# A change to a kernel

A Trainium2 kernel in Tile for eight cores. Each change is traced through the code before it is run; then its result is given, and at the end why.

## The inputs

From the reference program:

~~~python
kernel_name = 'mk_early_fusion_d1_tok_img768_r4_27a20b'
~~~

The reference program's inputs, by name, type and shape, before any split over the cores:

~~~text
x: bfloat16 [16, 3, 112, 112]
txt: bfloat16 [16, 128, 192]
L0_tok_W: bfloat16 [768, 192]
L0_tok_b: bfloat16 [192]
L0_tok_cls_token: bfloat16 [1, 1, 192]
L0_attn_w_qkv: bfloat16 [576, 192]
L0_attn_b_qkv: bfloat16 [576]
L0_attn_w_out: bfloat16 [192, 192]
L0_attn_b_out: bfloat16 [192]
L0_ffn_router_w: bfloat16 [8, 192]
L0_ffn_probe_w: bfloat16 [24, 192]
L0_ffn_router_emb: bfloat16 [8, 24]
L0_ffn_fatigue: bfloat16 [8]
L0_ffn_energy: bfloat16 [8]
L0_ffn_w_fast1: bfloat16 [8, 192, 768]
L0_ffn_w_slow1: bfloat16 [8, 192, 768]
L0_ffn_h_fast1: bfloat16 [8, 192, 768]
L0_ffn_m_gate1: bfloat16 [8]
L0_ffn_b1: bfloat16 [8, 768]
L0_ffn_w_fast2: bfloat16 [8, 768, 192]
L0_ffn_w_slow2: bfloat16 [8, 768, 192]
L0_ffn_h_fast2: bfloat16 [8, 768, 192]
L0_ffn_m_gate2: bfloat16 [8]
L0_ffn_b2: bfloat16 [8, 192]
~~~

## The kernel

This version passes the check below.

~~~python
import itertools
from concourse import bass, mybir
from concourse.libnrt import PhysicalAddress
from concourse.masks import make_identity
from concourse.replica_groups import get_dma_mask_from_physical, logical_to_physical_core_id
F32 = mybir.dt.float32
BF = mybir.dt.bfloat16
FH = mybir.dt.float16
U32 = mybir.dt.uint32
I32 = mybir.dt.int32
ET = mybir.EngineType
AF = mybir.ActivationFunctionType
ALU = mybir.AluOpType
AX = mybir.AxisListType
ALL = ("core_a", "core_b", "hbm")
GROUPS = [list(range(8))]
E_DIM = 192
NH = 12
def input_shard_spec():
    spec = {"x": (ALL, None, None, None), "txt": (ALL, None, None)}
    for n in ("w_fast1", "w_slow1", "h_fast1", "w_fast2", "w_slow2", "h_fast2"):
        spec["L0_ffn_" + n] = (ALL, None, None)
    spec["L0_ffn_m_gate1"] = (ALL,)
    spec["L0_ffn_m_gate2"] = (ALL,)
    spec["L0_ffn_b1"] = (ALL, None)
    return spec
def kernel(tc, ins, outs):
    nc = tc.nc
    out = outs[0]
    V, S, P, T, SY = nc.vector, nc.scalar, nc.gpsimd, nc.tensor, nc.sync
    g = lambda n: ins["L0_ffn_" + n]
    KP = lambda a: 96 + a
    seg = lambda ap: ap.rearrange("p (s c) -> p s c", c=206)[:, :, 0:178]
    with (
        tc.sbuf_pool(name="sb", bufs=1) as sb,
        tc.sbuf_pool(name="hp", bufs=1) as hp,
    ):
        def ld(eng, shape, src, name):
            t = sb.tile(shape, BF, name=name)
            eng.dma_start(out=t[:], in_=src)
            return t
        tile = lambda shape, dt, name: sb.tile(shape, dt, name=name)
        xs = tile([48, 157, 16], BF, "xs")
        h0t = tile([128, 2, E_DIM], BF, "h0t")
        wtok = tile([48, 16, E_DIM], BF, "wtok")
        wqkv = tile([72, 8, E_DIM], BF, "wqkv")
        wout = tile([96, 2, E_DIM + 1], BF, "wout")
        tokb = tile([1, E_DIM], BF, "tokb")
        clsv = tile([1, E_DIM], BF, "clsv")
        brow = tile([97, 576], BF, "brow")
        enf = tile([1, 16], BF, "enf")
        wf1, hf1, ws1 = [tile([97, 2, 768], BF, n) for n in ("wf1", "hf1", "ws1")]
        wf2, hf2, ws2 = [tile([128, 6, E_DIM], BF, n) for n in ("wf2", "hf2", "ws2")]
        rw = tile([8, E_DIM], BF, "rw")
        pw = tile([24, E_DIM], BF, "pw")
        emb = tile([8, 24], BF, "emb")
        b2 = tile([8, E_DIM], BF, "b2")
        mg = tile([128, 2], BF, "mg")
        mg32 = tile([128, 2], F32, "mg32")
        ident = tile([128, 128], FH, "ident")
        identb = tile([128, 128], BF, "identb")
        identp = tile([128, 128], FH, "identp")
        indp = tile([1, 128], BF, "indp")
        indc = tile([1, 128], BF, "indc")
        nhalf = tile([128, 3], F32, "nhalf")
        w1m = tile([128, 2, 768], BF, "w1m")
        w2m = tile([128, 6, E_DIM], BF, "w2m")
        w1all = tile([128, 8, 2, 768], BF, "w1all")
        w2all = tile([128, 8, 6, E_DIM], BF, "w2all")
        xT = tile([97, 2, 412], FH, "xT")
        h0T = tile([96, 2, 3, 128], FH, "h0T")
        oT = tile([97, 2, 3, 128], FH, "oT")
        qT = tile([128, 3, 412], FH, "qT")
        kT = tile([128, 3, 412], FH, "kT")
        qa = tile([128, 3, 384], FH, "qa")
        wqT = tile([97, 2, 2, NH, 32], FH, "wqT")
        wvT = tile([97, 2, E_DIM], FH, "wvT")
        woT = tile([97, 2, E_DIM], FH, "woT")
        msp = tile([128, 3, 3, 4, 32], FH, "msp")
        vT = tile([128, 2, NH, 17], FH, "vT")
        vP = tile([128, 2, NH, 17], FH, "vP")
        pT02 = tile([128, NH, 2, 178], FH, "pT02")
        pT1 = tile([128, NH, 206], FH, "pT1")
        pf02 = pT02[:].rearrange("p h i q -> p (h i q)")
        iot = tile([128, 3, 8], F32, "iot")
        iotf = tile([128, 768], FH, "iotf")
        ones = tile([128, 128], BF, "ones")
        tri = tile([128, 128], BF, "tri")
        x2b = tile([128, 3, 256], BF, "x2b")
        ysb2 = [tile([128, 2, 512], BF, f"yb{i}") for i in range(2)]
        ysort = tile([128, 2, 1080], BF, "ysort")
        evp = tile([64, 8, 2, E_DIM], BF, "evp")
        evt = tile([128, 8, 2, E_DIM], BF, "evt")
        wrN = tile([96, 2, 40], FH, "wrN")
        wz = tile([97, 2, 40], FH, "wz")
        bias = tile([128, 8], F32, "bias")
        h0q = tile([128, E_DIM], FH, "h0q")
        xw = xs[:, 1:157, :].rearrange("p (i t) x -> p i (t x)", i=2)[:, :, 0:784].rearrange("p i (h w) -> p i h w", h=7)
        def ld(eng, t, src):
            eng.dma_start(out=t, in_=src)
        def loads():
            V.memset(xs[:, 0:1, :], 0.0)
            V.memset(xs[:, 50:79, :], 0.0)
            for s in range(2):
                ld(P, h0t[64 * s : 64 * s + 64, :, :], ins["txt"].rearrange("i (p s) e -> s p i e", s=2)[s])
            ld(S, wtok[:], ins["L0_tok_W"].rearrange("(p x) e -> p x e", p=48))
            for c in range(3):
                for i in range(2):
                    ld((SY, P if c == 2 else S)[i], xw[16 * c : 16 * c + 16, i],
                       ins["x"][i, c, :, :].rearrange("(hp py) w -> py hp w", py=16))
            ld(SY, wqkv[:], ins["L0_attn_w_qkv"].rearrange("(p t) e -> p t e", t=8))
            ld(SY, brow[96:97, 0:576], ins["L0_attn_b_qkv"][:].unsqueeze(0))
            for t, n in ((wf1, "w_fast1"), (hf1, "h_fast1"), (ws1, "w_slow1")):
                ld(SY, t[0:96, :, :], g(n)[0, :, :].rearrange("(p a) f -> p a f", a=2))
            ld(SY, wf1[96:97, 1, :], g("b1")[:, :])
            for t, n in ((wf2, "w_fast2"), (hf2, "h_fast2"), (ws2, "w_slow2")):
                ld(SY, t[:], g(n)[0, :, :].rearrange("(p m) c -> p m c", m=6))
            ld(SY, wout[:, :, 0:E_DIM], ins["L0_attn_w_out"].rearrange("(p t) e -> p t e", t=2))
            ld(SY, wout[:, :, E_DIM : E_DIM + 1], ins["L0_attn_b_out"].rearrange("(p t) -> p t", t=2).unsqueeze(2))
            ld(SY, rw[:], g("router_w")[:, :])
            ld(SY, pw[:], g("probe_w")[:, :])
            ld(SY, emb[:], g("router_emb")[:, :])
            ld(SY, b2[:], g("b2")[:, :])
            ld(SY, enf[:, 0:8], g("energy")[:].unsqueeze(0))
            ld(SY, enf[:, 8:16], g("fatigue")[:].unsqueeze(0))
        def constants():
            make_identity(nc, ident[:])
            ld(P, tokb[:], ins["L0_tok_b"][:].unsqueeze(0))
            ld(P, clsv[:], ins["L0_tok_cls_token"][0, :, :])
            for i in range(2):
                ld(P, mg[:, i : i + 1], g(f"m_gate{i + 1}")[:].unsqueeze(0).to_broadcast([128, 1]))
            P.memset(nhalf[:], -0.5)
            P.memset(indp[:], 0.0)
            P.memset(indp[:, 1:50], 1.0)
            P.memset(indp[:, 79:128], 1.0)
            P.memset(indc[:], 0.0)
            P.memset(indc[:, 0:1], 1.0)
            P.memset(indc[:, 78:79], 1.0)
            P.memset(ones[:], 1.0)
            V.memset(msp[:], 0.0)
            V.tensor_copy(identb[:], ident[:])
            V.memset(wqT[:], 0.0)
            V.memset(wqT[96:97, 1, 1, :, 16:17], 1.0)
            V.memset(xT[96:97, :, :], 1.0)
            V.memset(kT[:, :, 178:206], 0.0)
            V.memset(qT[:, :, 178:206], 0.0)
        def constants2():
            P.memset(vT[:, :, :, 16:17], 1.0)
            P.memset(vP[:], 0.0)
            P.memset(vP[0:50, 0, :, 16:17], 1.0)
            P.memset(vP[64:128, 1, :, 16:17], 1.0)
            P.memset(pT1[:, :, 0:14], 1.0)
            P.memset(pT1[:, :, 192:206], 1.0)
            P.iota(iot[:], pattern=[[0, 3], [1, 8]], base=0, channel_multiplier=0, allow_small_or_imprecise_dtypes=True)
            P.iota(iotf[:], pattern=[[1, 768]], base=1, channel_multiplier=0, allow_small_or_imprecise_dtypes=True)
            P.memset(w1m[96:128, 0, :], 0.0)
            P.memset(w1m[96:128, 1, :], 0.0)
            P.memset(t1[96:97, 1, :], 0.0)
            P.affine_select(out=tri[:], in_=ones[:], compare_op=ALU.is_ge, fill=0.0, base=0, pattern=[[1, 128]], channel_multiplier=-1)
        t1 = ws1
        t2 = ws2
        fl = lambda t: t.rearrange("p m c -> p (m c)")
        def scale2():
            S.activation(fl(t2[:]), fl(ws2[:]), AF.Copy, scale=mg32[:, 1:2])
        def add1():
            V.tensor_tensor(out=fl(wf1[0:96]), in0=fl(wf1[0:96]), in1=fl(hf1[0:96]), op=ALU.add)
        def scale1():
            V.tensor_scalar(out=fl(t1[0:96]), in0=fl(ws1[0:96]), scalar1=mg32[0:96, 0:1], scalar2=None, op0=ALU.mult)
        def merge1(a):
            src = lambda t: t[0 : 96 + a, a, :].rearrange("p (k m) -> p m k", m=6)
            P.tensor_tensor(out=w1m[0 : 96 + a, a, :].rearrange("p (m k) -> p m k", m=6), in0=src(t1), in1=src(wf1), op=ALU.add)
        def add2():
            P.tensor_tensor(out=fl(wf2[:]), in0=fl(wf2[:]), in1=fl(hf2[:]), op=ALU.add)
        def spread():
            with tc.collective(replica_groups=GROUPS, shared_outs=[w1all[:], w2all[:]], sems=2) as cc:
                s1, s2 = cc.sems
                def cast(dst, src, sem):
                    return cc.remote_dma_broadcast_einops(
                        dst[:].rearrange("p r a f -> p r (a f)"), fl(src[:]), remote_sem=sem, repeat="R p f -> S p R f")
                i1 = cast(w1all, w1m, s1)
                late_memsets()
                P.tensor_tensor(out=fl(w2m[:]), in0=fl(wf2[:]), in1=fl(t2[:]), op=ALU.add)
                i2 = cast(w2all, w2m, s2)
                cc.wait_inc(s1, i1, acquire=[w1all[:]])
                cc.wait_inc(s2, i2, acquire=[w2all[:]])
        def late_memsets():
            P.tensor_copy(identp[:].rearrange("k (s p) -> k s p", s=2), ident[:].rearrange("k (p s) -> k s p", s=2))
            P.memset(x2b[:, :, 96:128], 0.0)
            P.memset(x2b[:, :, 224:256], 0.0)
            P.memset(x2b[:, :, 224:225], 1.0)
            for i in range(2):
                P.memset(ysb2[i][:, :, 0:356], 0.0)
            P.memset(ysort[:, :, 712:768], 0.0)
            P.memset(oT[96:97, :, :, :], 1.0)
        h0p = sb.tile([128, E_DIM], F32, name="h0p")
        h0 = [h0t[:, 0, :], h0p[:], h0t[:, 1, :]]
        def ln_stats(src, name):
            st = hp.tile([128, 6], F32, name=f"st{name}")
            V.bn_stats(out=st[:], in_=src)
            mv = hp.tile([128, 2], F32, name=f"mv{name}")
            V.bn_aggr(out=mv[:], in_=st[:])
            ve = hp.tile([128, 1], F32, name=f"ve{name}")
            V.tensor_scalar(out=ve[:], in0=mv[:, 1:2], scalar1=1e-5, scalar2=None, op0=ALU.add)
            rs = hp.tile([128, 1], F32, name=f"rs{name}")
            P.tensor_tensor(out=rs[:], in0=ve[:], in1=nhalf[:, 0:1], op=ALU.pow)
            return mv, rs
        def ln_norm(src, st, name):
            xn = hp.tile([128, E_DIM], FH, name=f"xn{name}")
            V.tensor_scalar(out=xn[:], in0=src, scalar1=st[0][:, 0:1], scalar2=st[1][:], op0=ALU.subtract, op1=ALU.mult)
            return xn
        with tc.psum_pool(name="psB", bufs=3) as psB:
            ring = itertools.cycle(range(3))
            sct = lambda dt=F32, shape=None: psB.tile(shape or [128, 4, 256], dt, name=f"sc{next(ring)}", bufs=1)
            ring2 = itertools.cycle(range(2))
            smt = lambda dt, shape: psB.tile(shape, dt, name=f"so{next(ring2)}", bufs=1)
            def untranspose(pt, xn):
                for a in range(2):
                    T.transpose(pt[:, a, :], xn[:, 96 * a : 96 * a + 96], ident[:])
            with tc.manual_schedule(engines={ET.PE, ET.DVE, ET.Activation, ET.Pool, ET.SP}):
                loads()
                constants()
                idle = smt(F32, [128, 512])
                for i in range(10):
                    T.matmul(idle[:], lhsT=msp[:, 0, 0, :, :].rearrange("p j d -> p (j d)"),
                             rhs=msp[:].rearrange("p t g j d -> p (t g j d)")[:, 0:512], start=True, stop=True)
                sa = [ln_stats(h0[t], f"a{t}") for t in (0, 2)]
                xn0 = ln_norm(h0[0], sa[0], "a0")
                xn2 = ln_norm(h0[2], sa[1], "a2")
                pe_ = smt(F32, [128, 512])
                pe = pe_[:, 0:E_DIM]
                for x in range(16):
                    T.matmul(pe, lhsT=xs[:, 0:128, x], rhs=wtok[:, x, :], start=(x == 0), stop=False)
                T.matmul(pe, lhsT=indp[:], rhs=tokb[:], start=False, stop=False)
                T.matmul(pe, lhsT=indc[:], rhs=clsv[:], start=False, stop=True)
                s1 = ln_stats(pe, "a1")
                S.copy(h0p[:], pe)
                constants2()
                pt0 = smt(FH, [96, 2, 128])
                untranspose(pt0, xn0)
                V.tensor_copy(xT[0:96, :, 0:128], pt0[:])
                pwq = sct(BF, [96, 2, 1024])
                for a in range(2):
                    for t in range(8):
                        T.transpose(pwq[:, a, 72 * t : 72 * t + 72], wqkv[:, t, 96 * a : 96 * a + 96], identb[0:72, 0:72])
                pt2 = sct(FH, [96, 2, 128])
                untranspose(pt2, xn2)
                wsrc = lambda a, k: pwq[:, a, 0:576].rearrange("e (t p) -> e t p", p=72)[:, :, 24 * k : 24 * k + 24]
                wsrch = lambda a, k: wsrc(a, k).rearrange("e t (h y) -> e h y t", y=2)
                wdst = lambda a, k: wqT[0:96, a, k, :, 0:16].rearrange("e h (y t) -> e h y t", y=2)
                for a in range(2):
                    S.mul(wdst(a, 0), wsrch(a, 0), 0.25)
                S.mul(wqT[96:97, 1, 0, :, 0:16], brow[96:97, 0:192].rearrange("p (h d) -> p h d", h=NH), 0.25)
                S.copy(xT[0:96, :, 256:384], pt2[:])
                for a in range(2):
                    V.tensor_copy(wdst(a, 1), wsrch(a, 1))
                V.tensor_copy(wqT[96:97, 1, 1, :, 0:16], brow[96:97, 192:384].rearrange("p (h d) -> p h d", h=NH))
                xn1 = ln_norm(h0p[:], s1, "a1")
                pt1 = smt(FH, [96, 2, 128])
                untranspose(pt1, xn1)
                S.copy(xT[0:96, :, 128:256], pt1[:])
                pval = sct()[:, 0, 0:1]
                T.matmul(pval, lhsT=indp[:], rhs=ones[0:1, 0:1], start=True, stop=False)
                T.matmul(pval, lhsT=indc[:], rhs=ones[0:1, 0:1], start=False, stop=True)
                def raw_transpose(t):
                    src, i_, dt = (h0q[:], ident, FH) if t == 1 else (h0[t], identb, BF)
                    pt = smt(dt, [96, 2, 128])
                    for c in range(2):
                        T.transpose(pt[:, c, :], src[:, c::2], i_[:])
                    S.copy(h0T[:, :, t, :], pt[:])
                V.tensor_copy(mg32[:], mg[:])
                padv = hp.tile([128, 1], F32, name="padv")
                V.tensor_scalar(out=padv[:], in0=pval, scalar1=99.0, scalar2=-99.0, op0=ALU.mult, op1=ALU.add)
                V.tensor_scalar(out=iot[:, 1, :], in0=iot[:, 1, :], scalar1=padv[:], scalar2=None, op0=ALU.add)
                def project(gq):
                    for qk in (1, 0):
                        pp = smt(F32, [128, 512])
                        for a in range(2):
                            T.matmul(pp[:, 0:356], lhsT=wqT[0 : KP(a), a, qk, 4 * gq : 4 * gq + 4, :], rhs=seg(xT[0 : KP(a), a, :]), start=(a == 0), stop=(a == 1))
                        (V.tensor_copy if gq == 2 or gq + qk == 0 else S.copy)(seg((qT, kT)[qk][:, gq, :]), pp[:, 0:356].rearrange("p (s c) -> p s c", s=2))
                def values():
                    pv = sct()
                    for t in range(3):
                        for a in range(2):
                            T.matmul(pv[:, t, 0:192], lhsT=xT[0 : KP(a), a, 128 * t : 128 * t + 128], rhs=wvT[0 : KP(a), a, :], start=(a == 0), stop=(a == 1))
                    pvv = pv[:, :, 0:192].rearrange("p t (h d) -> p t h d", h=NH)
                    S.copy(vT[:, :, :, 0:16], pvv[:, 0:3:2])
                    S.copy(vP[0:50, 0, :, 0:16], pvv[0:50, 1])
                    S.copy(vP[64:128, 1, :, 0:16], pvv[64:128, 1])
                    V.memset(vP[64:78, 1, :, :], 0.0)
                def scores(ps, kind, gq, jp, lhs, rhs, w):
                    for i in range(2):
                        for jj in range(2):
                            j = 2 * jp + jj
                            if kind == "T":
                                c0, m, off, slot = 256 * i, 128, 0, i
                            else:
                                c0, m, off, slot = 128 + 64 * i, 64, 64 * i, 0
                            T.matmul(ps[off : off + m, 2 * jj + slot, 0:178],
                                     lhsT=lhs[32 * j : 32 * j + 32, gq, c0 : c0 + m],
                                     rhs=rhs[32 * j : 32 * j + 32, gq, 206 * i : 206 * i + 178],
                                     start=True, stop=True, tile_position=(32 * j, off))
                def maxes(gq, kind, jp):
                    ps = sct()
                    scores(ps, kind, gq, jp, qT, kT, 0)
                    js = slice(2 * jp, 2 * jp + 2)
                    pv = ps[:].rearrange("p (j t) c -> p j t c", j=2)
                    if kind == "T":
                        V.tensor_reduce(out=msp[:, 0::2, gq, js, 16].rearrange("p t j -> p j t"), in_=pv[:, :, :, 0:178], axis=AX.X, op=ALU.max, negate=True)
                    else:
                        V.tensor_reduce(out=msp[:, 1, gq, js, 16], in_=pv[:, :, 0, 0:178], axis=AX.X, op=ALU.max, negate=True)
                def fold(gq):
                    pm = smt(F32, [128, 512]) if gq < 2 else sct(F32, [128, 1024])
                    T.matmul(pm[:, 0:384], lhsT=ident[:], rhs=qT[:, gq, 0:384], start=True, stop=False)
                    for t in range(3):
                        T.matmul(pm[:, 128 * t : 128 * t + 128], lhsT=msp[:, t, gq, :, :].rearrange("p j d -> p (j d)"), rhs=ident[:], start=False, stop=(t == 2))
                    S.copy(qa[:, gq, :], pm[:, 0:384])
                def exps(gq, kind, jp):
                    ps = sct()
                    scores(ps, kind, gq, jp, kT, qa, 1)
                    pv = ps[:].rearrange("p (j t) c -> p j t c", j=2)
                    h = 4 * gq + 2 * jp
                    if kind == "T":
                        S.activation(pT02[:, h : h + 2, :, :], pv[:, :, :, 0:178], AF.Exp)
                    else:
                        S.activation(pT1[:, h : h + 2, 14:192], pv[:, :, 0, 0:178], AF.Exp)
                def av(gq, ts):
                    for t in ts:
                        for h in range(4 * gq, 4 * gq + 4):
                            hs = slice(17 * h, 17 * h + 17)
                            for i in (t // 2,) if t != 1 else (0, 1):
                                if t != 1:
                                    o_, w, q = po02[:, i, hs], 128, 50 * i
                                else:
                                    o_, w, q = po1[64 * i : 64 * i + 64, hs], 64, (-14 if i else 128)
                                c0 = (2 * h + i) * 178 + q
                                T.matmul(o_, lhsT=pf02[:, c0 : c0 + w], rhs=vT[:, i, h, :], start=True, stop=False)
                                T.matmul(o_, lhsT=pT1[:, h, 14 + q : 14 + q + w], rhs=vP[:, i, h, :], start=False, stop=True)
                sq = hp.tile([8, 24], F32, name="sq")
                nsq = hp.tile([8, 2], F32, name="nsq")
                rn = hp.tile([8, 1], F32, name="rn")
                ef = hp.tile([1, 8], F32, name="ef")
                efh = hp.tile([1, 8], FH, name="efh")
                def router_norm():
                    V.tensor_tensor(out=sq[:], in0=emb[:], in1=emb[:], op=ALU.mult)
                    V.tensor_reduce(out=nsq[:, 0:1], in_=sq[:], axis=AX.X, op=ALU.add)
                    V.tensor_scalar(out=nsq[:, 1:2], in0=nsq[:, 0:1], scalar1=1e-24, scalar2=None, op0=ALU.max)
                    P.tensor_tensor(out=rn[:], in0=nsq[:, 1:2], in1=nhalf[0:8, 0:1], op=ALU.pow)
                gn = hp.tile([8, 1], F32, name="gn")
                rwb = hp.tile([8, E_DIM], F32, name="rwb")
                rwc = hp.tile([8, E_DIM], FH, name="rwc")
                pwc = hp.tile([24, E_DIM], FH, name="pwc")
                embu = hp.tile([8, 24], FH, name="embu")
                ebT = hp.tile([24, 8], FH, name="ebT")
                cm = hp.tile([24, 2], F32, name="cm")
                def router_rows():
                    V.tensor_tensor(out=gn[:], in0=nsq[:, 0:1], in1=rn[:], op=ALU.mult)
                    V.tensor_reduce(out=cm[:, 0:1], in_=pw[:], axis=AX.X, op=ALU.add)
                    V.tensor_scalar(out=gn[:], in0=gn[:], scalar1=0.02 / E_DIM, scalar2=0.02 / E_DIM, op0=ALU.mult, op1=ALU.add)
                    V.tensor_scalar(out=cm[:, 0:1], in0=cm[:, 0:1], scalar1=-1.0 / E_DIM, scalar2=None, op0=ALU.mult)
                    V.tensor_scalar(out=rwb[:], in0=rw[:], scalar1=gn[:], scalar2=None, op0=ALU.add)
                    V.tensor_scalar(out=pwc[:], in0=pw[:], scalar1=cm[:, 0:1], scalar2=None, op0=ALU.add)
                    V.tensor_reduce(out=cm[0:8, 1:2], in_=rwb[:], axis=AX.X, op=ALU.add)
                    V.tensor_scalar(out=embu[:], in0=emb[:], scalar1=rn[:], scalar2=0.02, op0=ALU.mult, op1=ALU.mult)
                    V.tensor_scalar(out=cm[0:8, 1:2], in0=cm[0:8, 1:2], scalar1=-1.0 / E_DIM, scalar2=None, op0=ALU.mult)
                    V.tensor_tensor(out=ef[:], in0=enf[:, 0:8], in1=enf[:, 8:16], op=ALU.subtract)
                    V.tensor_scalar(out=rwc[:], in0=rwb[:], scalar1=cm[0:8, 1:2], scalar2=None, op0=ALU.add)
                    V.tensor_scalar(out=efh[:], in0=ef[:], scalar1=0.1, scalar2=None, op0=ALU.mult)
                def out_weights():
                    pw_ = smt(BF, [97, 2, 192])
                    for t in range(2):
                        for a in range(2):
                            T.transpose(pw_[0 : KP(a), t, 96 * a : 96 * a + 96], wout[:, t, 96 * a : 96 * a + KP(a)], identb[0:96, 0:96])
                    for a in range(2):
                        S.copy(woT[0 : KP(a), a, :].rearrange("e (f t) -> e t f", t=2), pw_[0 : KP(a), :, 96 * a : 96 * a + 96])
                def router_cols():
                    T.matmul(po1[0:24, 256:264], lhsT=embu[:], rhs=ident[0:8, 0:8], start=True, stop=True)
                    for t in range(2):
                        T.matmul(po1[0:96, 272 + 40 * t : 280 + 40 * t], lhsT=rwc[:, t::2], rhs=ident[0:8, 0:8], start=True, stop=True)
                        T.matmul(po1[0:96, 288 + 40 * t : 312 + 40 * t], lhsT=pwc[:, t::2], rhs=ident[0:24, 0:24], start=True, stop=True)
                    V.tensor_copy(ebT[:], po1[0:24, 256:264])
                    src = po1[0:96, 272:352].rearrange("p (t f) -> p t f", t=2)
                    V.tensor_copy(wrN[:, :, 0:8], src[:, :, 0:8])
                    V.tensor_copy(wrN[:, :, 16:40], src[:, :, 16:40])
                def router_out():
                    for t in range(2):
                        T.matmul(po1[0:96, 352 + 8 * t : 360 + 8 * t], lhsT=pwc[:, t::2], rhs=ebT[:], start=True, stop=True)
                    T.matmul(po1[:, 368:376], lhsT=ones[0:1, :], rhs=efh[:], start=True, stop=True)
                    V.tensor_copy(wrN[:, :, 8:16], po1[0:96, 352:368].rearrange("p (t f) -> p t f", t=2))
                    V.tensor_copy(bias[:], po1[:, 368:376])
                def router_through():
                    for a in range(2):
                        o_ = po1[0 : KP(a), 416 + 48 * a : 456 + 48 * a]
                        for t in range(2):
                            T.matmul(o_, lhsT=wout[:, t, 96 * a : 96 * a + KP(a)], rhs=wrN[:, t, :], start=(t == 0), stop=(t == 1))
                    for a in range(2):
                        V.tensor_copy(wz[0 : KP(a), a, :], po1[0 : KP(a), 416 + 48 * a : 456 + 48 * a])
                units = [("T", 0), ("T", 1), ("P", 0), ("P", 1)]
                project(0)
                for a in range(2):
                    S.copy(wvT[0:96, a, :].rearrange("e (p t) -> e p t", t=8), wsrc(a, 2).rearrange("e t p -> e p t"))
                S.copy(wvT[96:97, 1, :], brow[96:97, 384:576])
                def M(gq, n):
                    maxes(gq, *units[n])
                def E(gq, n):
                    exps(gq, *units[n])
                M(0, 0)
                M(0, 1)
                project(1)
                scale2()
                S.copy(h0q[:], h0p[:])
                add2()
                M(0, 2)
                raw_transpose(0)
                M(0, 3)
                raw_transpose(2)
                add1()
                M(1, 0)
                scale1()
                merge1(0)
                merge1(1)
                router_norm()
                spread()
                values()
                fold(0)
                project(2)
                M(1, 1)
                E(0, 0)
                raw_transpose(1)
                M(1, 2)
                E(0, 1)
                M(1, 3)
                E(0, 2)
                E(0, 3)
                M(2, 0)
                fold(1)
                M(2, 1)
                E(1, 0)
                out_weights()
                M(2, 2)
                E(1, 1)
                M(2, 3)
                E(1, 2)
                E(1, 3)
                fold(2)
                router_rows()
                po1 = psB.tile([128, 512], F32, name="so0", bufs=1)
                po02 = psB.tile([128, 2, 256], F32, name="so1", bufs=1)
                av(0, (0, 2))
                E(2, 0)
                E(2, 1)
                av(0, (1,))
                router_cols()
                E(2, 2)
                av(1, (0, 2))
                router_out()
                E(2, 3)
                av(1, (1,))
                router_through()
                po = [po02[:, 0, 0:204], po1[:, 0:204], po02[:, 1, 0:204]]
                po = [p.rearrange("p (h d) -> p h d", h=NH) for p in po]
                z = [po1[:, 256 + 64 * t : 296 + 64 * t] for t in range(3)]
                acc = tile([128, 3, E_DIM], F32, "acc")
                acc16 = tile([128, E_DIM], FH, "acc16")
                ons = [hp.tile([128, NH, 16], FH, name=f"on{t}") for t in range(3)]
                mv2 = [hp.tile([128, 2], F32, name=f"mvb{t}") for t in range(3)]
                lg = hp.tile([128, 3, 8], F32, name="lg")
                mx = hp.tile([128, 3, 8], F32, name="mx")
                mi = hp.tile([128, 3, 8], U32, name="mi")
                pq = hp.tile([128, 3, 24], F32, name="pq")
                ns = hp.tile([128, 3], F32, name="ns")
                vg = hp.tile([128, 3, 2], F32, name="vg")
                rr = hp.tile([128, 3, 2], F32, name="rr")
                def s_attend(t):
                    av(2, (t,))
                rcs = [hp.tile([128, NH, 1], F32, name=f"rc{t}") for t in range(3)]
                def s_rec(t):
                    V.reciprocal(out=rcs[t][:], in_=po[t][:, :, 16:17])
                def s_norm(t):
                    V.tensor_tensor(out=ons[t][:], in0=po[t][:, :, 0:16], in1=rcs[t][:].to_broadcast([128, NH, 16]), op=ALU.mult)
                def s_turn(t):
                    pt = sct(FH, [96, 2, 128])
                    untranspose(pt, ons[t][:].rearrange("p h d -> p (h d)"))
                    S.copy(oT[0:96, :, t, :], pt[:])
                def s_proj(t):
                    pj = sct(F32, [128, 1024])[:, 0:E_DIM]
                    for a in range(2):
                        T.matmul(pj, lhsT=oT[0 : KP(a), a, t, :], rhs=woT[0 : KP(a), a, :], start=(a == 0), stop=(a == 1))
                    for c in range(2):
                        T.matmul(z[t], lhsT=h0T[:, c, t, :], rhs=wrN[:, c, :], start=(c == 0), stop=False)
                    for a in range(2):
                        T.matmul(z[t], lhsT=oT[0 : KP(a), a, t, :], rhs=wz[0 : KP(a), a, :], start=False, stop=(a == 1))
                    V.tensor_tensor(out=acc[:, t, :], in0=pj, in1=h0[t], op=ALU.add)
                    S.activation(pq[:, t, :], z[t][:, 16:40], AF.Square, accum_out=ns[:, t : t + 1])
                def s_stat(t):
                    st = hp.tile([128, 6], F32, name=f"stb{t}")
                    V.bn_stats(out=st[:], in_=acc[:, t, :])
                    return st
                sts = {}
                def s_stat1(t):
                    sts[t] = s_stat(t)
                def s_stat2(t):
                    V.bn_aggr(out=mv2[t][:], in_=sts[t][:])
                def s_guard1(t):
                    V.tensor_scalar(out=vg[:, t, 0:1], in0=mv2[t][:, 1:2], scalar1=1e-5, scalar2=None, op0=ALU.add)
                def s_guard2(t):
                    V.scalar_tensor_tensor(out=vg[:, t, 1:2], in0=vg[:, t, 0:1], scalar=1e-24, in1=ns[:, t : t + 1], op0=ALU.mult, op1=ALU.max)
                def s_log1(t):
                    V.scalar_tensor_tensor(out=lg[:, t, :], in0=z[t][:, 0:8], scalar=rr[:, t, 0:1], in1=bias[:], op0=ALU.mult, op1=ALU.add)
                def s_log2(t):
                    V.scalar_tensor_tensor(out=lg[:, t, :], in0=z[t][:, 8:16], scalar=rr[:, t, 1:2], in1=lg[:, t, :], op0=ALU.mult, op1=ALU.add)
                def s_max(t):
                    V.max(out=mx[:, t, :], in_=lg[:, t, :])
                def s_idx(t):
                    V.max_index(out=mi[:, t, :], in_max=mx[:, t, :], in_values=lg[:, t, :])
                def normed(t):
                    V.tensor_scalar(out=x2b[:, t, :].rearrange("p (a c) -> p a c", a=2)[:, :, 0:96], in0=acc[:, t, :].rearrange("p (c a) -> p a c", a=2),
                                    scalar1=mv2[t][:, 0:1], scalar2=rr[:, t, 0:1], op0=ALU.subtract, op1=ALU.mult)
                order = (0, 2, 1)
                for t in order:
                    s_attend(t)
                s_rec(0)
                s_rec(2)
                s_norm(0)
                s_norm(2)
                s_rec(1)
                s_norm(1)
                def s_pow(ts):
                    n = len(range(3)[ts])
                    P.tensor_tensor(out=rr[:, ts, :], in0=vg[:, ts, :], in1=nhalf[:, 0:n].unsqueeze(2).to_broadcast([128, n, 2]), op=ALU.pow)
                for t in order:
                    s_turn(t)
                s_proj(0)
                s_proj(2)
                for step in (s_stat1, s_stat2, s_guard1, s_guard2):
                    step(0)
                    step(2)
                s_pow(slice(0, 3, 2))
                s_proj(1)
                for step in (s_stat1, s_stat2, s_guard1, s_guard2):
                    step(1)
                s_pow(slice(1, 2))
                for step in (s_log1, s_log2, s_max, s_idx):
                    step(0)
                    step(2)
                s_log1(1)
                normed(0)
                s_log2(1)
                normed(2)
                s_max(1)
                s_idx(1)
                P.tensor_copy(acc16[:], acc[:, 1, :])
                P.memset(evp[0:1, 0, 0, 0:2], 0.0)
                P.memset(evt[0:1, 0, 0, 0:2], 0.0)
                mm = hp.tile([128, 3, 2, 2, 8], BF, name="mm")
                iob = iot[:].unsqueeze(2).to_broadcast([128, 3, 2, 8])
                mib = mi[:, :, 0:2].unsqueeze(3).to_broadcast([128, 3, 2, 8])
                V.tensor_tensor(out=mm[:, :, :, 0, :], in0=iob, in1=mib, op=ALU.is_equal)
                V.tensor_tensor(out=mm[:, :, :, 1, :], in0=iob, in1=mib, op=ALU.is_gt)
                normed(1)
                pcnt = po02[:].rearrange("p a f -> p (a f)")
                ptot = pcnt[:, 0:16].rearrange("p (k e) -> p k e", k=2)
                prk = pcnt[:, 256:280].rearrange("p (k e) -> p k e", k=3)
                for t in range(3):
                    for j in range(2):
                        T.matmul(ptot, lhsT=ones[:], rhs=mm[:, t, j, :, :], start=(t + j == 0), stop=(t + j == 3))
                for t in range(3):
                    seq = [(tri, t, j) for j in range(2)] + [(ones, u, j) for u in range(t) for j in range(2)]
                    for n, (w, u, j) in enumerate(seq):
                        T.matmul(prk[:, t, :], lhsT=w[:], rhs=mm[:, u, j, 0, :], start=(n == 0), stop=(n == len(seq) - 1))
                cnt = hp.tile([1, 16], I32, name="cnt")
                msum = hp.tile([128, 3, 8], F32, name="msum")
                V.tensor_tensor(out=msum[:], in0=mm[:, :, 0, 0, :], in1=mm[:, :, 1, 0, :], op=ALU.add)
                V.tensor_scalar(out=cnt[:, 0:8], in0=ptot[0:1, 0, :], scalar1=1.0, scalar2=None, op0=ALU.max)
                V.tensor_copy(cnt[:, 8:16], ptot[0:1, 1, :])
                rk = sb.tile([128, 3, 8], F32, name="rk")
                V.tensor_tensor(out=rk[:], in0=prk, in1=msum[:], op=ALU.mult)
                offs = sb.tile([128, 1, 8], F32, name="offs")
                V.tensor_copy(offs[:], ptot[:, 1:2, :])
        why = "counts are clamped to 1..356 and offsets to 0..712 by construction"
        NMAX = 356
        gs = [sb.tile([128, 3, NMAX], BF, name=f"gs{i}") for i in range(3)]
        xg = [sb.tile([128, 2, 512], BF, name=f"xg{i}") for i in range(3)]
        hr = [sb.tile([128, 2, 512], BF, name=f"hr{i}") for i in range(3)]
        hx = [sb.tile([128, 6, 512], BF, name=f"hx{i}") for i in range(2)]
        gp = sb.tile([128, 3, 2, 768], FH, name="gp")
        gpa = sb.tile([128, 3, 768], FH, name="gpa")
        gpT = sb.tile([128, 6, 384], FH, name="gpT")
        with tc.psum_pool(name="psD", bufs=4) as psD:
            sh = lambda ap, eng, e: ap.shape_from_register(eng.shape_register(e))
            def onehot(e):
                for t in range(3):
                    V.tensor_scalar(out=gs[e % 3][:, t, :], in0=iotf[:, 0:NMAX], scalar1=rk[:, t, e : e + 1], scalar2=None, op0=ALU.is_equal)
            def warm(ps, n):
                for i in range(n):
                    T.matmul(ps, lhsT=ident[:], rhs=iotf[:, 0:512], start=True, stop=True)
            def gather(e):
                px = psD.tile([128, 2, 512], F32, name="pp")
                warm(px[:, 0, :], 1 if e else 0)
                for a in range(2):
                    for t in range(3):
                        T.matmul(sh(px[:, a, 0:NMAX], T, e), lhsT=x2b[:, t, 128 * a : 128 * a + 128], rhs=sh(gs[e % 3][:, t, :], T, e), start=(t == 0), stop=(t == 2))
                S.activation(sh(xg[e % 3][:, :, 0:NMAX], S, e), sh(px[:, :, 0:NMAX], S, e), AF.Copy)
            def fc1(e, mps):
                for mp in mps:
                    ph = psD.tile([128, 2, 512], F32, name="pp")
                    for mi_ in range(2):
                        m = 2 * mp + mi_
                        for a in range(2):
                            T.matmul(sh(ph[:, mi_, 0:NMAX], T, e), lhsT=w1all[:, e, a, 128 * m : 128 * m + 128], rhs=sh(xg[e % 3][:, a, 0:NMAX], T, e), start=(a == 0), stop=(a == 1))
                    r = hr[mp]
                    if e < 5 and mp > 0:
                        S.activation(sh(r[:, :, 0:NMAX], S, e), sh(ph[:, :, 0:NMAX], S, e), AF.Relu)
                    else:
                        V.tensor_scalar(out=sh(r[:, :, 0:NMAX], V, e), in0=sh(ph[:, :, 0:NMAX], V, e), scalar1=0.0, scalar2=None, op0=ALU.max)
                    S.activation(sh(hx[e % 2][:, 2 * mp : 2 * mp + 2, 0:NMAX], S, e), sh(r[:, :, 0:NMAX], S, e), AF.Square)
            def fc2(e):
                py = psD.tile([128, 2, 512], F32, name="pp")
                for a in range(2):
                    for m in range(6):
                        T.matmul(sh(py[:, a, 0:NMAX], T, e), lhsT=w2all[:, e, m, 64 * a : 64 * a + 128], rhs=sh(hx[e % 2][:, m, 0:NMAX], T, e), start=(m == 0), stop=(m == 5))
                if e < 4:
                    S.activation(sh(ysb2[e % 2][:, :, 0:NMAX], S, e), sh(py[:, :, 0:NMAX], S, e), AF.Copy)
                else:
                    V.tensor_scalar(out=sh(ysb2[e % 2][:, :, 0:NMAX], V, e), in0=sh(py[:, :, 0:NMAX], V, e), scalar1=1.0, scalar2=None, op0=ALU.mult)
                (V if e == 7 else P).tensor_copy(ysort[:, :, bass.ds(orr[e], NMAX)], ysb2[e % 2][:, :, 0:NMAX])
            turn = [ident[:], identp[:], ident[:]]
            def scat(k):
                pt = psD.tile([128, 2, 512], F32, name="pp")
                for t in range(3):
                    T.matmul(pt[:, 0, 128 * t : 128 * t + 128], lhsT=gpa[:, t, 128 * k : 128 * k + 128], rhs=turn[t], start=True, stop=True)
                S.copy(gpT[:, k, :], pt[:, 0, 0:384])
            def load_counts(et, eng, dims):
                _, nr = nc.values_load_multi_w_load_instructions(cnt[0:1, 0:8], engines=[et], min_val=1, max_val=NMAX, skip_runtime_bounds_check_because=why)
                for e in range(0, 8, 4):
                    eng.move_shape([eng.shape_register(e + i) for i in range(4)], [[(1, nr[e + i])] + dims for i in range(4)])
            sink = sb.tile([128, 1], F32, name="sink")
            slot = sb.tile([128, 3, 2], F32, name="slot")
            g12 = sb.tile([128, 3, 2, 1], F32, name="g12")
            gT = sb.tile([8, 3, 128], BF, name="gT")
            def slots():
                rko = hp.tile([128, 3, 1, 8], F32, name="rko")
                V.tensor_tensor(out=rko[:, :, 0, :], in0=rk[:], in1=offs[:].to_broadcast([128, 3, 8]), op=ALU.add)
                rks = hp.tile([128, 3, 2, 8], F32, name="rks")
                V.tensor_tensor(out=rks[:], in0=mm[:, :, :, 0, :], in1=rko[:].to_broadcast([128, 3, 2, 8]), op=ALU.mult)
                d = hp.tile([128, 3, 1], F32, name="d")
                V.tensor_tensor(out=d[:], in0=mx[:, :, 1:2], in1=mx[:, :, 0:1], op=ALU.subtract)
                V.tensor_reduce(out=slot[:], in_=rks[:], axis=AX.X, op=ALU.add)
                ex = hp.tile([128, 3, 1], F32, name="ex")
                S.activation(ex[:], d[:], AF.Exp)
                return ex
            def gating(ex):
                d = hp.tile([128, 3, 1], F32, name="d1")
                V.tensor_scalar(out=d[:], in0=ex[:], scalar1=1.0, scalar2=None, op0=ALU.add)
                V.reciprocal(out=g12[:, :, 0, :], in_=d[:])
                V.tensor_tensor(out=g12[:, :, 1, :], in0=g12[:, :, 0, :], in1=ex[:], op=ALU.mult)
            def bias_gates():
                gm = hp.tile([128, 3, 2, 8], F32, name="gm")
                V.tensor_tensor(out=gm[:], in0=mm[:, :, :, 0, :], in1=g12[:].to_broadcast([128, 3, 2, 8]), op=ALU.mult)
                gb = hp.tile([128, 3, 8], BF, name="gb")
                V.tensor_tensor(out=gb[:], in0=gm[:, :, 0, :], in1=gm[:, :, 1, :], op=ALU.add)
                return gb
            def bias_transpose(gb):
                pg = psD.tile([8, 3, 128], F32, name="pp")
                for t in range(3):
                    T.matmul(pg[:, t, :], lhsT=gb[:, t, :], rhs=turn[t], start=True, stop=True)
                S.copy(gT[:], pg[:])
            def weights(t):
                for j in range(2):
                    V.tensor_scalar(out=gp[:, t, j, :], in0=iotf[:], scalar1=slot[:, t, j : j + 1], scalar2=g12[:, t, j, :], op0=ALU.is_equal, op1=ALU.mult)
                P.tensor_tensor(out=gpa[:, t, :], in0=gp[:, t, 0, :], in1=gp[:, t, 1, :], op=ALU.add)
            with tc.manual_schedule(engines={ET.PE, ET.DVE, ET.Activation}):
                load_counts(ET.PE, T, [])
                load_counts(ET.Activation, S, [(512, 2)])
                onehot(0)
                gather(0)
                onehot(1)
                load_counts(ET.DVE, V, [(512, 2)])
                _, orr = nc.values_load_multi_w_load_instructions(cnt[0:1, 8:16], engines=[ET.Pool, ET.DVE], min_val=0, max_val=712, skip_runtime_bounds_check_because=why)
                gather(1)
                onehot(2)
                for e in range(8):
                    fc1(e, (0, 1, 2))
                    if e < 6:
                        gather(e + 2)
                    if e > 0:
                        fc2(e - 1)
                    if e < 5:
                        onehot(e + 3)
                    if e == 0:
                        ex = slots()
                    if e == 1:
                        gating(ex)
                    if 1 < e < 5:
                        weights(e - 2)
                    if e == 4:
                        gb = bias_gates()
                    if e == 5:
                        bias_transpose(gb)
                    if e > 4:
                        scat(2 * (e - 5))
                        scat(2 * (e - 5) + 1)
                fc2(7)
                pa = [psD.tile([128, 2, 512], F32, name="pp") for i in range(2)]
                po = [pa[0][:, 0, 0:192], pa[0][:, 1, 0:192], pa[1][:, 0, 0:192]]
                warm(pa[1][:, 1, :], 2)
                for t in (1, 2, 0):
                    T.matmul(po[t], lhsT=gT[:, t, :], rhs=b2[:], start=True, stop=False)
                T.matmul(po[1], lhsT=identp[:], rhs=acc16[:], start=False, stop=False)
                V.tensor_copy(sink[:], pa[1][:, 1, 0:1])
            yk = sb.tile([128, 6, E_DIM], BF, name="yk")
            with tc.manual_schedule(engines={ET.PE, ET.DVE, ET.Activation}):
                def untr(k2):
                    for j in range(2):
                        ks = slice(128 * (2 * k2 + j), 128 * (2 * k2 + j) + 128)
                        T.matmul(pts[k2][:, 192 * j : 192 * j + 128], lhsT=ysort[:, 0, ks], rhs=identb[:], start=True, stop=True)
                        T.matmul(pts[k2][:, 192 * j + 128 : 192 * j + 192], lhsT=ysort[:, 1, ks], rhs=identb[:, 64:128], start=True, stop=True)
                    (V.tensor_copy if k2 == 1 else S.copy)(yk[:, 2 * k2 : 2 * k2 + 2, :], pts[k2][:, 0:384])
                pts = [psD.tile([128, 2, 512], F32, name="pp")[:, 0, :] for i in range(2)] + [pa[1][:, 1, :]]
                for k2 in range(3):
                    untr(k2)
                ysb = [sb.tile([128, E_DIM], BF, name=f"ysb{t}") for t in range(3)]
                for t in (1, 2, 0):
                    for k in range(6):
                        T.matmul(po[t], lhsT=gpT[:, k, 128 * t : 128 * t + 128], rhs=yk[:, k, :], start=False, stop=(k == 5))
                    if t == 1:
                        V.tensor_copy(ysb[t][:], po[t])
                    else:
                        V.tensor_tensor(out=ysb[t][:], in0=po[t], in1=acc[:, t, :], op=ALU.add)
        with tc.collective(replica_groups=GROUPS, shared_outs=[evp[:], evt[:]], sems=3) as cc:
            of = out.rearrange("(r i) n c -> i r (n c)", i=2)
            for arm in tc.SwitchCoreId([ET.Pool, ET.SP, ET.Activation], n=128):
                rank = arm.logical % 8
                phys = [logical_to_physical_core_id(arm.logical - rank + r) for r in range(8)]
                dst = PhysicalAddress.from_phys(phys[0])
                to = dict(pid=dst.pnc, routing_id=dst.rid, dma_engine_mask=get_dma_mask_from_physical(phys[rank], phys[0]))
                for s in range(2):
                    cc.remote_dma(evp[:, rank, s, :], ysb[1][64 * s : 64 * s + 64, :], remote_sem=cc.sems[0], **to)
                for i in (1, 0):
                    for s in range(2):
                        cc.remote_dma(evt[64 * i : 64 * i + 64, rank, s, :], ysb[2 * i][64 * s : 64 * s + 64, :], remote_sem=cc.sems[1 + i], **to)
                if rank == 0:
                    total = sum(get_dma_mask_from_physical(phys[r], phys[0]).bit_count() for r in range(8))
                    cc.wait_inc(cc.sems[0], 2 * total, acquire=[evp[:]])
                    for i, eng in ((0, SY), (1, S)):
                        eng.dma_start(out=of[i, :, 0 : 50 * E_DIM].rearrange("r (p f) -> p r f", f=2 * E_DIM), in_=evp[39 * i : 39 * i + 25, :, :, :].rearrange("p r s c -> p r (s c)"))
                    for i, eng in ((1, SY), (0, S)):
                        cc.wait_inc(cc.sems[1 + i], 2 * total, acquire=[evt[64 * i : 64 * i + 64]])
                        eng.dma_start(out=of[i, :, 50 * E_DIM : 178 * E_DIM].rearrange("r (p f) -> p r f", f=2 * E_DIM),
                                      in_=evt[64 * i : 64 * i + 64, :, :, :].rearrange("p r s c -> p r (s c)"))
~~~

## The check

Each version is built for the chip and then run in the instruction-level simulator with its race detector on. The run must end, and the outputs must be finite and agree with the reference within bounds. A version can fail by a data race, a semaphore race, a deadlock, NaN or inf, wrong values, a read of memory that it has not written, or a refusal by the build. The simulator fills memory that was never written with NaN and refuses most reads of bytes that still belong to an earlier tile. Tile gives a tile its slot at its first write; tiles of one tag take their slots in the order in which the code first writes them, while other ready work may be reordered; a deadlock over slots is found when the kernel is built.

## Change 1, to the kernel above

~~~diff
--- before.py
+++ after.py
@@ -613,16 +613,24 @@
                     else:
                         V.tensor_scalar(out=sh(r[:, :, 0:NMAX], V, e), in0=sh(ph[:, :, 0:NMAX], V, e), scalar1=0.0, scalar2=None, op0=ALU.max)
                     S.activation(sh(hx[e % 2][:, 2 * mp : 2 * mp + 2, 0:NMAX], S, e), sh(r[:, :, 0:NMAX], S, e), AF.Square)
-            def fc2(e):
+            def fc2(e, orr):
                 py = psD.tile([128, 2, 512], F32, name="pp")
-                for a in range(2):
-                    for m in range(6):
+                order = [(a, m) for a in range(2) for m in range(6)] if e < 7 else [(a, m) for m in range(6) for a in range(2)]
+                for a, m in order:
+                    if e == 7 and m == 0:
+                        T.matmul(py[:, a, 0:NMAX], lhsT=w2all[:, e, m, 64 * a : 64 * a + 128], rhs=hx[e % 2][:, m, 0:NMAX], start=True, stop=False)
+                    else:
                         T.matmul(sh(py[:, a, 0:NMAX], T, e), lhsT=w2all[:, e, m, 64 * a : 64 * a + 128], rhs=sh(hx[e % 2][:, m, 0:NMAX], T, e), start=(m == 0), stop=(m == 5))
+                if e == 7:
+                    V.tensor_copy(ysort[:, 0, bass.ds(orr[7], NMAX)], py[:, 0, 0:NMAX])
+                    S.copy(ysort[:, 1, bass.ds(orr[7], NMAX)], py[:, 1, 0:NMAX])
+                    V.memset(ysort[:, :, 712:768], 0.0)
+                    return
                 if e < 4:
                     S.activation(sh(ysb2[e % 2][:, :, 0:NMAX], S, e), sh(py[:, :, 0:NMAX], S, e), AF.Copy)
                 else:
                     V.tensor_scalar(out=sh(ysb2[e % 2][:, :, 0:NMAX], V, e), in0=sh(py[:, :, 0:NMAX], V, e), scalar1=1.0, scalar2=None, op0=ALU.mult)
-                (V if e == 7 else P).tensor_copy(ysort[:, :, bass.ds(orr[e], NMAX)], ysb2[e % 2][:, :, 0:NMAX])
+                P.tensor_copy(ysort[:, :, bass.ds(orr[e], NMAX)], ysb2[e % 2][:, :, 0:NMAX])
             turn = [ident[:], identp[:], ident[:]]
             def scat(k):
                 pt = psD.tile([128, 2, 512], F32, name="pp")
@@ -675,7 +683,7 @@
                 gather(0)
                 onehot(1)
                 load_counts(ET.DVE, V, [(512, 2)])
-                _, orr = nc.values_load_multi_w_load_instructions(cnt[0:1, 8:16], engines=[ET.Pool, ET.DVE], min_val=0, max_val=712, skip_runtime_bounds_check_because=why)
+                _, orr = nc.values_load_multi_w_load_instructions(cnt[0:1, 8:15], engines=[ET.Pool], min_val=0, max_val=712, skip_runtime_bounds_check_because=why)
                 gather(1)
                 onehot(2)
                 for e in range(8):
@@ -683,7 +691,7 @@
                     if e < 6:
                         gather(e + 2)
                     if e > 0:
-                        fc2(e - 1)
+                        fc2(e - 1, orr)
                     if e < 5:
                         onehot(e + 3)
                     if e == 0:
@@ -695,11 +703,13 @@
                     if e == 4:
                         gb = bias_gates()
                     if e == 5:
+                        _, last = nc.values_load_multi_w_load_instructions(cnt[0:1, 15:16], engines=[ET.Activation, ET.DVE], min_val=0, max_val=712, skip_runtime_bounds_check_because=why)
+                        orr = (*orr, *last)
                         bias_transpose(gb)
                     if e > 4:
                         scat(2 * (e - 5))
                         scat(2 * (e - 5) + 1)
-                fc2(7)
+                fc2(7, orr)
                 pa = [psD.tile([128, 2, 512], F32, name="pp") for i in range(2)]
                 po = [pa[0][:, 0, 0:192], pa[0][:, 1, 0:192], pa[1][:, 0, 0:192]]
                 warm(pa[1][:, 1, :], 2)
@@ -712,10 +722,14 @@
                 def untr(k2):
                     for j in range(2):
                         ks = slice(128 * (2 * k2 + j), 128 * (2 * k2 + j) + 128)
-                        T.matmul(pts[k2][:, 192 * j : 192 * j + 128], lhsT=ysort[:, 0, ks], rhs=identb[:], start=True, stop=True)
-                        T.matmul(pts[k2][:, 192 * j + 128 : 192 * j + 192], lhsT=ysort[:, 1, ks], rhs=identb[:, 64:128], start=True, stop=True)
+                        for a in range(2):
+                            o_ = pts[k2][:, 192 * j + 64 * a : 192 * j + 64 * a + 128]
+                            if k2 < 2:
+                                T.transpose(o_, ysort[:, a, ks], identb[:])
+                            else:
+                                T.matmul(o_, lhsT=ysort[:, a, ks], rhs=identb[:], start=True, stop=True)
                     (V.tensor_copy if k2 == 1 else S.copy)(yk[:, 2 * k2 : 2 * k2 + 2, :], pts[k2][:, 0:384])
-                pts = [psD.tile([128, 2, 512], F32, name="pp")[:, 0, :] for i in range(2)] + [pa[1][:, 1, :]]
+                pts = [psD.tile([128, 2, 1024], BF, name="pp")[:, 0, :] for i in range(2)] + [pa[1][:, 1, :]]
                 for k2 in range(3):
                     untr(k2)
                 ysb = [sb.tile([128, E_DIM], BF, name=f"ysb{t}") for t in range(3)]
~~~

### Trace

1. Hunks in order.
 - `fc2(e, orr)`: for e == 7 the matmul order becomes m outer, a inner. The two m == 0 matmuls take full-width operands `py[:, a, 0:NMAX]` and `hx[e % 2][:, m, 0:NMAX]`.
 - For e == 7, `ysb2` is bypassed. DVE copies bank a = 0 of `py` to `ysort`, ScalarE copies bank a = 1, and then DVE clears `ysort[:, :, 712:768]`.
 - The other experts always use `P.tensor_copy`.
 - Offsets: `cnt[8:15]` goes to Pool only. `cnt[15:16]` goes to Activation and DVE at e == 5, appended to `orr`.
 - `untr`: two 128-wide outputs per j at column offsets 0 and 64, as transposes for k2 < 2 and matmuls for k2 == 2.
 - `pts[0:2]` become `[128, 2, 1024]` BF under tag "pp".

2. Offsets. `cnt[0:1, 8:15]` yields seven values, indices 0 to 6. Calls fc2(0) to fc2(6) use `orr[e]` only in `P.tensor_copy`, and Pool holds all seven. The call at e = 5 is fc2(4), at e = 6 fc2(5), at e = 7 fc2(6). The append at e = 5 precedes fc2(7), which reads `orr[7]`, the eighth item, on DVE and Activation. Both engines are named in the second load. `cnt` was written in full by two DVE instructions in the earlier block. Index and engine agree.

3. PSUM groups in fc2(7). `py` is 2 × 512 fp32, so a = 0 is one 2 KiB bank and a = 1 the next. Does interleaving a and m clear an open group? The Trainium skill's PSUM page states that a starting matmul clears the written bits over the one bank containing its output. The two groups lie in different banks, so (0,0), (1,0), (0,1), (1,1) ... (1,5) keep their sums. The m = 1..5 matmuls touch only the first n7 columns; columns n7..355 hold the m = 0 product alone. The full-width start therefore serves to give all 356 PSUM columns a write before the full-width copies read them.

4. What does that full-width start read? `rhs=hx[e % 2][:, m, 0:NMAX]` is `hx[1][:, 0, 0:356]`. The writers of `hx` are the lines `S.activation(sh(hx[e % 2][:, 2 * mp : 2 * mp + 2, 0:NMAX], S, e), ...)` alone. `sh` replaces the shape by the register set in `load_counts(ET.Activation, S, [(512, 2)])`, whose column count is `nr[e]`, the expert's token count. No memset names `hx`; `late_memsets` fills `ysb2`, `x2b`, `ysort` and `oT`, and the diff adds only a `ysort` memset.

5. By hand for `hx[1]`: expert 1 writes n1 columns from 0, expert 3 n3, expert 5 n5, expert 7 n7. Columns at or beyond max(n1, n3, n5, n7) have no writer. There are 356 tokens with two choices each, 712 in all, so the average is 89 per expert. Column 355 of `hx[1]` is written only if one odd expert is chosen by every token. For any ordinary routing, columns up to 355 are left unwritten on all 128 partitions. `hx` tiles come from `sb` with bufs=1 and distinct names, so no earlier tile of the same tag has filled them. These bytes hold NaN in the simulator.

6. Could the unshaped operand be cut by something else? The branch `if e == 7 and m == 0` omits `sh` on both output and rhs. The access is static and 356 wide. It is not cut.

7. Where do the bad columns go? The matmul makes each output column from its own rhs column, so columns 0..n7-1 of `py` are sound. Columns past the written extent of `hx[1]` become NaN in `py`. The copies put them at `ysort` columns orr[7] + k. Offsets are exclusive prefix counts, so orr[7] + n7 = 712. Everything past n7 lands at 712 and above, with end at most 712 + 356 = 1068, inside 1080. If n7 is 0 the clamp makes it 1 and the offset is 712, which also lands there.

8. `V.memset(ysort[:, :, 712:768], 0.0)` then clears the columns that `untr` reads (0..767). It overlaps both dynamic writes, so it is ordered after the ScalarE copy by a generated wait. NaN in 768..1067 is never read. So the final output would be finite if nothing objected on the way. That closes the route to a bad output, but not the read itself: the matmul still consumes never-written SBUF, and `py` and `ysort` carry NaN.

9. Engine legality of the copies. DVE and ScalarE read fp32 PSUM and write bf16 SBUF, which is allowed. They read different banks of `py`. DVE needs the a = 0 group and ScalarE the a = 1 group, both waiting on TensorE.

10. `untr` values. Weight slices are `64 * a : 64 * a + 128`, so `ysort[:, 1]` holds features 64..191. The output at offset 64 for a = 1 covers 192j + 64 .. 192j + 191; columns 64..127 are rewritten with the same features computed from a = 1. The result equals the old layout. For k2 == 2 both matmuls start, so the second overwrites its own columns; its clearing of bits leaves the data of columns 0..63 in place. The a = 0 data survives.

11. Transposes. Input, identity and output are all BF, matching the rule that a transpose writes the input dtype. Each output is 128 contiguous 2-byte elements from an even offset, so each pair fills an aligned word, as the PSUM page requires. The highest column is 192 + 64 + 128 = 384 of 1024. A tile is 2 × 1024 × 2 B = 4 KiB, the same two banks as the fp32 tile. DVE and ScalarE may read bf16 from PSUM.

12. Slots. Tag "pp" has four slots of 4 KiB, filling PSUM. After fc2(7), two `pa` and two `pts` tiles occupy four. `py` of fc2(7) is released by its two copies, which need TensorE work already issued ahead and earlier `ysort` writes from Pool. No cycle appears.

13. Weighing. Offsets, groups, overlapping transposes and slots hold. The remaining fault is the full-width `hx[1][:, 0, 0:NMAX]`, whose tail no instruction writes; it is read on every schedule, at fc2(7). The memset hides it from the output only. The forecast is a failure at that matmul as a read of never-written memory, with a detected NaN on the way as the nearest alternative and a pass possible only if neither is reported.

Verdict before the run: it reads memory that it has not written, or goes out of bounds (chance of passing: 27 in 100).

### Result

The version read memory that it had not written, or went out of bounds.

~~~text
concourse.bass_interp.WorkerFailure: Worker process crashed during simulation: 1 (exit code 1), 2 (exit code 1), 3 (exit code 1), 4 (exit code 1), 5 (exit code 1), 6 (exit code 1), 7 (exit code 1), 8 (exit code 1)
Worker 1 raised RuntimeError: Attempt to read data for sbuf tensor hx1_858 (id: 130) accessed memory that's partially uninitialized
(The other workers' errors are in this exception's `raised`, and on stderr.)
~~~

## Trying a fix

Steps 4 and 5 found it: tensor hx1_858, "partially uninitialized", is `hx[1]`, read by the unshaped `m == 0` operand. All eight workers crashed; only Worker 1's text is shown. A repair can write plane 0, columns 0..355, before expert 1 squares into it.

~~~diff
--- before.py
+++ after.py
@@ -678,4 +678,5 @@
                 P.tensor_tensor(out=gpa[:, t, :], in0=gp[:, t, 0, :], in1=gp[:, t, 1, :], op=ALU.add)
             with tc.manual_schedule(engines={ET.PE, ET.DVE, ET.Activation}):
+                P.memset(hx[1][:, 0, 0:NMAX], 0.0)
                 load_counts(ET.PE, T, [])
                 load_counts(ET.Activation, S, [(512, 2)])
~~~

The clear covers exactly the 356 columns that both full-width matmuls read, and the later shaped squares overwrite only their prefixes, so the tails are zero or an earlier expert's finite values. Products beyond n7 land at column 712 or higher and are cleared up to 767. The tile is not enlarged. The main risks are code the crash never reached: the offset held by two engines, the partial accumulation in `py`, and the overlapping transposes. By the trace these hold. Chance of passing: 82 in 100.

The patched version passed the check.

The pass confirms that writing plane 0 of `hx[1]` removes the refused read; nothing ran on a chip. The patch only quiets the check: the full-width operand now holds defined values, but the extra products are still discarded, so the outputs are what they would be without the memset. It gives up no part of the change and adds one Pool memset, which expert 1's first squares must follow. The split copies and the overlapping transposes passed with it, but no run tested them alone.

## Why change 1 failed

The deciding rule, in the stated check and in the message, is that memory never written may as a rule not be read as a matmul's moving operand, even when the result is discarded. Before the change the output and the moving operand of these matmuls went through `sh`, and the full-width copy into `ysort` read `ysb2`, which `P.memset(ysb2[i][:, :, 0:356], 0.0)` had cleared.

On a chip (not run) the stale columns stay in their own output columns, land in `ysort` at 712 and above, and are cleared up to 768 or never read. By the code only the checker objects.

The trace in hindsight. The forecast before the first run was right, and steps 4 and 5, which hold, decided it. Step 8 is worded too widely: of the columns 0..767 that `untr` reads, `V.memset(ysort[:, :, 712:768], 0.0)` clears only 712..767, which is all that its argument needs. In step 11, 384 is the exclusive end of the output; the highest column is 383, which changes nothing there. The result settles the doubt left in step 13, whether the read itself is reported although the `ysort` memset hides its effect: it is, at the read. Steps 9 to 12 cleared the split copies, the overlapping transposes and the slots; the patched version keeps those lines and passed, which agrees with them in the simulator.

To carry over. When a register-shaped matmul operand is widened to a static size so that a later full-width read finds written PSUM, check that the widened input was itself written to that width, even if the extra output columns are discarded.
